# A change to a kernel

A Trainium2 kernel in raw Bass. Each change is traced through the code before it is run; then its result is given, and at the end why.

## The inputs

From the reference program:

~~~python
kernel_name = 'mk_early_fusion_d1_tok_img768_r4_15b259'
~~~

The reference program's inputs, by name, type and shape:

~~~text
x: float32 [32, 224, 224, 3]
txt: float32 [32, 77, 192]
L0_tok_W: float32 [192, 768]
L0_tok_b: float32 [192]
L0_tok_cls_token: float32 [1, 1, 192]
L0_tok_pos_embed: float32 [1, 197, 192]
L0_attn_Wq: float32 [192, 192]
L0_attn_bq: float32 [192]
L0_attn_Wk: float32 [192, 192]
L0_attn_bk: float32 [192]
L0_attn_Wv: float32 [192, 192]
L0_attn_bv: float32 [192]
L0_attn_Wo: float32 [192, 192]
L0_attn_bo: float32 [192]
L0_ffn_Wsc: float32 [192, 4]
L0_ffn_bsc: float32 [4]
L0_ffn_W1c: float32 [4, 192, 768]
L0_ffn_b1c: float32 [4, 768]
L0_ffn_W2c: float32 [4, 768, 192]
L0_ffn_b2c: float32 [4, 192]
L0_ffn_Wsu: float32 [192, 4]
L0_ffn_bsu: float32 [4]
L0_ffn_W1u: float32 [4, 192, 768]
L0_ffn_b1u: float32 [4, 768]
L0_ffn_W2u: float32 [4, 768, 192]
L0_ffn_b2u: float32 [4, 192]
~~~

## The kernel

This version passes the check below. Parts that the changes do not touch are left out, as marked.

~~~python
from contextlib import ExitStack
import numpy as np
import concourse.bass as bass
from concourse import mybir
F32 = mybir.dt.float32
BF16 = mybir.dt.bfloat16
F32R = mybir.dt.float32r
U32 = mybir.dt.uint32
ALU = mybir.AluOpType
ACT = mybir.ActivationFunctionType
AX = mybir.AxisListType
P = 128
B = 32
D = 192
NPATCH, NTXT = 196, 77
S = 1 + NPATCH + NTXT
HEADS, HD = 12, 16
JG, GH, SLOT = 3, 4, 32
IMG1 = 1 + NPATCH - P
TXT1 = P - IMG1
TL = S - 2 * P
NG = B // 4
# ... lines 23 to 28 stand in the diff
FF = 768
NX = 4
# ... lines 31 to 34 left out
UNIT = 9
ROWS = 256
# ... lines 37 to 39 left out
DEPTH = 4
TILES = -(-(CT + UT) // DEPTH) * DEPTH
RN = CT * ROWS
# ... lines 43 to 46 left out
RC = DX + D
# ... lines 48 to 52 left out
KTH = CT
CONSTS = dict(valid=COLS, ids=COLS, away=COLS, seg=NX * COLS, seg9=NX * UNIT, seg96=NX * FLAT, quarter=4, rank=NX, base=2 * NX,
# ... lines 55 to 69 stand in the diff
            return NG - 1
        g, rest = divmod(t - int(lag), 4)
# ... lines 72 to 76 left out
        for use, lag in FINAL.get(t, uses) if uses is STEADY else uses:
# ... lines 78 to 85 left out
        self.new, self.pre, self.mid, self.at, self.fin, self.end = (item(k, t) for k in range(6))
        self.hurried = t >= LAST + 7
        self.tail = {k: item(str(k), t) for k in (0, 1, 7, 8, 9, 10, 11, 12)}
class Routed:
    def __init__(self, sb):
        self.consts = sb("route_consts", [P, CWIDTH])
# ... lines 92 to 95 left out
        self.before = sb("before", [P, P])
        self.ones = sb("ones", [P, P])
        self.ident = sb("ident", [P, P])
        self.by_token = sb("by_token", [P, COLS, NE])
# ... lines 100 to 106 left out
        self.more = sb("more", [P, 2 * NX, KTH])
# ... lines 108 to 117 left out
        self.pad = sb("pad", [P, RW])
# ... lines 119 to 181 left out
def attention(nc, block, sem, H, A, K, rows_d, sorted_d, list_d, out):
    ctx = ExitStack()
    with ctx:
        def sb(name, shape, dt=F32):
            return ctx.enter_context(nc.sbuf_tensor(name, shape, dt))
# ... lines 187 to 190 left out
        ident, by_token, C = K.ident, K.by_token, K.c
        identb = sb("identb", [P, P], BF16)
        masks = sb("masks_f", [P, P])
        tmask_f = sb("tmask_f", [P, TL])
        capped = sb("capped", [P, GH, 2, P])
        tmask = sb("tmask", [P, TL], BF16)
        cosw = sb("cosw", [P, 3, 2 * D])
        sinw = sb("sinw", [P, 3, 2 * D])
# ... lines 199 to 207 stand in the diff
        stat = sb("stat", [P, 4, 2, 6])
        mv = sb("mv", [P, 4, 2, 2])
        veps = sb("veps", [P, 4, 2])
        rstd = sb("rstd", [P, 4, 2])
        xn = sb("xn", [P, 2, D])
        xnT = sb("xnT", [KC + 1, 2, 2 * P])
# ... lines 214 to 221 left out
        Usb = [sb(f"Usb{i}", [P, JG, S]) for i in range(2)]
        rec = sb("rec", [P, 3, HEADS])
# ... lines 224 to 230 stand in the diff
        ropeAt = sb("ropeAt", [P, 2 * D])
        ropeBt = sb("ropeBt", [P, 2 * D])
        rrt = sb("rrt", [P, 2 * HEADS, SLOT])
        QKTt = sb("QKTt", [P, 2 * JG, P])
        Vt = [[sb(f"Vt{i}_{k}", [P, HEADS, SLOT]) for k in range(4)] for i in range(2)]
        UsbT = sb("UsbT", [P, JG, P])
# ... lines 237 to 243 stand in the diff
        z = sb("z", [P, UNIT, 2, NX])
        ez = sb("ez", [P, UNIT, 2, NX])
        total = sb("total", [P, UNIT, 2])
        run_ = sb("run9", [P, NX, UNIT])
        rk = sb("rk9", [P, NX, UNIT])
        posf = sb("posf9", [P, UNIT])
        R = ps("round_banks", [P, 4, 512])
# ... lines 251 to 258 left out
        g_filled = sems("g_filled", 4)
        g_emptied = sems("g_emptied", 4)
        r_filled, r_emptied = sem("r_filled"), sem("r_emptied")
        capped_set, capped_read = sem("capped_set"), sem("capped_read")
        steps = sem("steps")
# ... lines 264 to 269 stand in the diff
        nmax_ready = sem("nmax_ready")
        mrow_in = sems("mrow_in", 2)
        exps, masked = sem("exps"), sem("masked")
        usbt_copied = sem("usbt_copied")
        xn2_ready, xn2t_ready = sem("xn2_ready"), sem("xn2t_ready")
        rows_out = sems("rows_out", 2)
        tails_out = sem("tails_out")
        nobody_set, padded = sem("nobody_set"), sem("padded")
# ... lines 278 to 286 stand in the diff
            return GEN[use, i] % 4
        def nth(use, i):
            return GEN[use, i] // 4 + 1
        def lanes(b):
            return slice(SLOT * (b % 4), SLOT * (b % 4) + TL)
        def tok(k):
            return slice(k * P, (k + 1) * P)
# ... lines 294 to 299 left out
        def _(sp):
            def load_x(b):
                sp.dma_start(xT[b % 2][:], A["xT"][b]).then_inc(x_in[b % 2], 16)
            def load_txt(b):
                sp.dma_start(h[b % 8][IMG1:P, 1, :], A["txt"][b, 0:TXT1, :]).then_inc(txt_in[b % 4], 16)
# ... lines 305 to 390 left out
        def _(pe):
            pe.wait_ge(first_in, 16 * len(first))
            def fill(use, i):
                if nth(use, i) > 1:
                    pe.wait_ge(g_emptied[bank(use, i)], nth(use, i) - 1)
                return G[bank(use, i)]
            def filled(use, i, mm):
                mm.then_inc(g_filled[bank(use, i)], 1)
            def have(use, i):
                pe.wait_ge(g_emptied[bank(use, i)], nth(use, i))
# ... lines 401 to 407 left out
            def embed(b, k):
# ... lines 409 to 411 left out
                cols, m = (slice(0, P), P) if k == 0 else (slice(P, NPATCH + 1), IMG1)
                for c in range(EC):
                    mm = pe.matmul(g[0:m, 0:D], xT[b % 2][:, c, cols], w_emb[:, c, :], start=(c == 0), stop=(c == EC - 1))
                filled(f"E{k}", b, mm)
            def turn_tokens(use, i, src, tiles):
                g = fill(use, i)
                for c in range(2):
                    for k in range(tiles):
                        x = src[:, k, c * KC:(c + 1) * KC] if tiles > 1 else src[:, c * KC:(c + 1) * KC]
                        mm = pe.transpose(g[0:KC, (c * tiles + k) * P:(c * tiles + k + 1) * P], x, ident[:])
                filled(use, i, mm)
            def project(use, i, xTs, w, k, cols):
                g = fill(use, i)
                o = g[:, 0:cols.stop - cols.start]
                pe.matmul(o, xTs[:, 0, tok(k)], w[0:KC + 1, 0, cols], start=True, stop=False)
                filled(use, i, pe.matmul(o, xTs[0:KC, 1, tok(k)], w[0:KC, 1, cols], start=False, stop=True))
            def project_out(b):
# ... lines 429 to 445 stand in the diff
                    for k in range(tiles):
                        x = src[:, k] if tiles > 1 else src[:]
                        mm = pe.transpose(g[:, (n * tiles + k) * P:(n * tiles + k + 1) * P],
                                          x[:, j * GH:(j + 1) * GH, :].rearrange("p h d -> p (h d)"), ident[:])
                filled(use, i, mm)
            def maxs(b, j):
                fill_round(f"M{j}", b)
                q = QKT[b % 3]
                for k, at in ((1, P), (0, 0)):
                    for i in range(GH):
                        rows = slice(SLOT * i, SLOT * (i + 1))
                        mm = pe.matmul(R[:, i, at:at + (k + 1) * P], q[rows, j, tok(k)], q[rows, JG + j, 0:(k + 1) * P],
                                       start=True, stop=True, skip_group_check=True)
                mm.then_inc(r_filled, 1)
            def maxs_tail(b):
# ... lines 461 to 465 left out
                for j in range(JG):
                    for i in range(GH):
                        rows = slice(SLOT * i, SLOT * (i + 1))
                        mm = pe.matmul(R[SLOT * j:SLOT * (j + 1), i, 0:S], q[rows, j, 2 * P:2 * P + SLOT], q[rows, JG + j, 0:S],
                                       start=False, stop=True, skip_group_check=True)
                mm.then_inc(r_filled, 1)
            def scores(b, j):
# ... lines 473 to 476 left out
                for klo, qlo, n, at in ((0, 0, S, 0), (P, P, S - P, S), (2 * P - o, 2 * P, TL, 2 * S - P)):
                    for i in range(GH):
                        rows = slice(SLOT * i, SLOT * (i + 1))
                        mm = pe.matmul(R[:, i, at:at + n], q[rows, JG + j, klo:klo + P], q[rows, j, qlo:qlo + n],
                                       start=True, stop=True, skip_group_check=True)
                mm.then_inc(r_filled, 1)
            def values(b, j):
# ... lines 484 to 486 left out
                for k, (lo, n, at) in enumerate(((0, S, 0), (P, S - P, S), (2 * P, TL, 2 * S - P))):
                    for i in range(GH):
                        v = V[b % 4][:, k, GH * j + i, :] if k < 2 else Vt[b // 4 % 2][b % 4][:, GH * j + i, :]
                        mm = pe.matmul(g[SLOT * i:SLOT * (i + 1), lo:S], v, pt[:, i, at:at + n], start=(k == 0), stop=(k == 2),
# ... lines 491 to 498 left out
            def turn_values(use, i, src, cols):
                g = fill(use, i)
                for j in range(JG):
                    mm = pe.transpose(g[:, j * P:(j + 1) * P], src[:, j, cols], ident[:])
                filled(use, i, mm)
# ... lines 504 to 509 stand in the diff
                    for c in range(3):
                        have(f"KQ{c}", t.mid)
# ... lines 512 to 522 left out
                if t.new is not None:
                    embed(t.new, 1)
                if t.mid is not None:
# ... lines 526 to 532 stand in the diff
                if t.fin is not None:
                    for j in range(JG):
                        have(f"PV{j}", t.fin)
# ... lines 536 to 539 left out
                if t.tail[1] is not None:
                    g = t.tail[1]
                    pe.wait_ge(rrt_ready, g + 1)
                    turn_heads("KQt0", g, rrt, 1, range(0, 4))
# ... lines 544 to 557 stand in the diff
                    have("Vt", t.at // 4)
                    values(t.at, 0)
                if t.tail[0] is not None:
# ... lines 561 to 574 stand in the diff
                if t.mid is not None:
                    maxs_tail(t.mid)
                if t.fin is not None:
# ... lines 578 to 600 stand in the diff
                    turn_heads("KQ1", t.pre, rr, 2, (2, 3))
                if t.mid is not None:
                    pe.wait_ge(nmax_ready, t.mid + 1)
                    g = fill("MT", t.mid)
                    filled("MT", t.mid, pe.transpose(g[:, 0:P], nm[:], ident[:]))
# ... lines 606 to 619 stand in the diff
            act.wait_ge(consts_set, n_set)
            def take(use, i):
                act.wait_ge(g_filled[bank(use, i)], nth(use, i))
                return G[bank(use, i)]
            def emptied(use, i, ins):
                ins.then_inc(g_emptied[bank(use, i)], 1)
            def copy_tokens(use, i, dst, tiles):
                g = take(use, i)
# ... lines 628 to 633 stand in the diff
                act.activation(PT[(JG * b + j) % 2][:], R[:, :, 0:438], ACT.Exp, scale=SCALE).then_inc(exps, 1)
            def attended(b, j):
                g = take(f"PV{j}", b)
# ... lines 637 to 641 left out
            for t in map(Turn, range(TURNS)):
# ... lines 643 to 656 left out
                if t.tail[1] is not None:
                    g = t.tail[1]
                    if g:
                        act.wait_ge(tails_copied, 4 * g)
# ... lines 661 to 670 stand in the diff
                    if t.at >= 2:
                        act.wait_ge(g_filled[bank("UT1", t.at - 2)], nth("UT1", t.at - 2))
# ... lines 673 to 676 left out
                if t.tail[8] is not None and not t.hurried:
                    if t.tail[8]:
                        act.wait_ge(g_filled[bank("WOt", t.tail[8] - 1)], nth("WOt", t.tail[8] - 1))
                    copy_tokens("ATt", t.tail[8], atttT, 1)
                if t.fin is not None:
                    if t.fin:
                        act.wait_ge(g_filled[bank("WO", t.fin - 1)], nth("WO", t.fin - 1))
                    copy_tokens("AT", t.fin, attT, 2)
# ... lines 685 to 694 stand in the diff
                if t.mid is not None:
                    if t.mid:
                        act.wait_ge(mrow_in[(t.mid - 1) % 2], 112 * ((t.mid - 1) // 2 + 1))
                    g = take("MT", t.mid)
                    emptied("MT", t.mid, act.activation(mT[:], g[:, 0:P], ACT.Copy))
                if t.at is not None:
                    weights(t.at, 2)
# ... lines 702 to 707 stand in the diff
                    emptied("Vt", g, ins)
                if t.pre is not None:
                    copy_heads(t.pre, 2)
        @block.gpsimd
        def _(pool):
# ... lines 713 to 715 left out
            pool.memset(K.pad[:, 0:RC + 1], 0.0).then_inc(pad_set, 1)
            pool.memset(K.pad[:, RC + 1:RW], NOWHERE).then_inc(pad_set, 1)
# ... lines 718 to 722 left out
                pool.memset(rr[:, k, HEADS:2 * HEADS, HD:HD + 1], 1.0).then_inc(consts_set, 1)
            pool.memset(rrt[:, HEADS:2 * HEADS, HD:HD + 1], 1.0).then_inc(consts_set, 1)
# ... lines 725 to 733 stand in the diff
                for at in (0, S):
                    pool.affine_select(x[:, :, at:at + P], x[:, :, at:at + P], [[0, GH], [1, P]], ALU.is_ge, 0.0, base=0, channel_multiplier=-1)
                pool.affine_select(x[:, :, 2 * S - P:438], x[:, :, 2 * S - P:438], [[0, GH], [1, TL]], ALU.is_ge, 0.0, base=o,
                                   channel_multiplier=-1).then_inc(masked, 1)
            def rope_add(b, k):
                pool.wait_ge(g_emptied[bank(f"QK{k}", b)], nth(f"QK{k}", b))
                if b and k == 0:
                    pool.wait_ge(g_filled[bank("KQ2", b - 1)], nth("KQ2", b - 1))
# ... lines 742 to 747 left out
            for t in map(Turn, range(TURNS)):
                if t.fin is not None:
                    b = t.fin
                    pool.wait_ge(g_emptied[bank("PV0", b)], nth("PV0", b))
                    pool.wait_ge(g_emptied[bank("PV1", b)], nth("PV1", b))
                    pool.wait_ge(g_emptied[bank("PV2", b)], nth("PV2", b))
                    if b % 4 == 0 and b:
                        pool.wait_ge(g_filled[bank("UTt", b // 4 - 1)], nth("UTt", b // 4 - 1))
# ... lines 756 to 761 left out
                if t.at is not None:
                    causal(t.at, 0)
# ... lines 764 to 771 stand in the diff
                if t.at is not None:
                    causal(t.at, 1)
                if t.pre is not None:
                    rope_add(t.pre, 1)
                    b = t.pre
                    if t.tail[1] is not None:
                        pool.wait_ge(g_emptied[bank("KQt0", t.tail[1])], nth("KQt0", t.tail[1]))
                        pool.wait_ge(g_emptied[bank("KQt1", t.tail[1])], nth("KQt1", t.tail[1]))
                    pool.tensor_copy(QKT[b % 3][:, :, 2 * P:S], QKTt[:, :, lanes(b)]).then_inc(tails_copied, 1)
                if t.tail[0] is not None:
                    g = t.tail[0]
                    pool.wait_ge(g_emptied[bank("QKt", g)], nth("QKt", g))
                    if g:
                        pool.wait_ge(g_filled[bank("KQt1", g - 1)], nth("KQt1", g - 1))
# ... lines 786 to 790 left out
                if n is not None:
                    if n < 2:
                        pool.wait_ge(stage_set, 1)
# ... lines 794 to 799 stand in the diff
                dve.memset(x[:], 1.0).then_inc(consts_set, 1)
# ... lines 801 to 807 stand in the diff
            dve.memset(K.ones[:], 1.0).then_inc(consts_set, 1)
            dve.wait_ge(first_in, 16 * len(first))
            dve.tensor_tensor(base[:], base[:], biasb[:], ALU.add).then_inc(base_set, 1)
            dve.tensor_copy(identb[:], ident[:]).then_inc(consts_set, 1)
            dve.wait_ge(consts_in, 16 * len(loads))
            dve.tensor_copy(tmask[:], tmask_f[:]).then_inc(consts_set, 1)
# ... lines 814 to 821 left out
            for i in range(2):
                for k in range(4):
                    dve.memset(Vt[i][k][lanes(k), :, HD:SLOT], 1.0).then_inc(consts_set, 1)
            dve.wait_ge(consts_set, n_set)
            def take(use, i):
                dve.wait_ge(g_filled[bank(use, i)], nth(use, i))
                return G[bank(use, i)]
            def emptied(use, i, ins):
                ins.then_inc(g_emptied[bank(use, i)], 1)
            def reduce_max(b, j):
                dve.wait_ge(r_filled, RND[f"M{j}", b] + 1)
                if j == 0 and b:
                    dve.wait_ge(g_filled[bank("MT", b - 1)], nth("MT", b - 1))
# ... lines 835 to 838 left out
                dve.tensor_tensor(capped[:], blocks[:, :, 0:3:2, :],
                                  masks[:].rearrange("p (a b k) -> p a b k", a=1, b=1).broadcast_to([P, GH, 2, P]), ALU.add).then_inc(capped_set, 1)
# ... lines 841 to 845 left out
            def aggr(which, n, after):
                dve.wait_ge(steps, after)
                for k in range(n):
                    ins = dve.bn_aggr(mv[:, which, k, :], stat[:, which, k, :])
# ... lines 850 to 855 stand in the diff
            def scale_tail(g):
                if g:
                    dve.wait_ge(g_filled[bank("XTt", g - 1)], nth("XTt", g - 1))
                dve.wait_ge(rstd_ready[LN1T], g + 1)
                scale(LN1T, 0, xnt[:], ht[g % 4][:]).then_inc(xnt_ready, 1)
# ... lines 861 to 875 left out
            cols = lambda u: slice(u * UNIT, (u + 1) * UNIT)
# ... lines 877 to 884 left out
            def choose(u):
# ... lines 886 to 894 left out
                for kind in range(2):
                    ins = dve.tensor_tensor(OH[:, kind, :, cols(u)].rearrange("p e c -> p c e"),
# ... lines 897 to 901 left out
            def position(u):
# ... lines 903 to 911 left out
                emptied("RK", u, dve.tensor_tensor(flat(rk[:]), flat(rk[:]), g[:, 0:n], ALU.add))
# ... lines 913 to 917 left out
                dve.tensor_tensor(K.pos[:, 0, cols(u)], posf[:], C["away"][:, cols(u)], ALU.add).then_inc(pos_ready, 1)
# ... lines 919 to 922 left out
                then(dve.tensor_tensor(K.counts[:, 0:NX], K.cnt[:], C["base"][:, 0:NX], ALU.subtract))
# ... lines 924 to 931 left out
                then(dve.tensor_tensor(K.used[:, 1:NX], K.first[:, 1:NX], K.first[:, 0:NX - 1], ALU.subtract))
# ... lines 933 to 940 stand in the diff
                    dve.wait_ge(late_set, n_late)
# ... lines 942 to 952 stand in the diff
                if t.end is not None:
                    b = t.end
                    dve.wait_ge(g_emptied[bank("WO", b)], nth("WO", b))
                    stats(LN2, 0, h[b % 8][:, 0, :])
                    aggr(LN2, 2, stats(LN2, 1, h[b % 8][:, 1, :]))
                if t.tail[9] is not None:
                    g = t.tail[9]
                    dve.wait_ge(g_emptied[bank("WOt", g)], nth("WOt", g))
# ... lines 961 to 969 left out
                if t.end is not None:
# ... lines 971 to 978 stand in the diff
                    b = t.new
                    g = take("E1", b)
                    emptied("E1", b, dve.tensor_tensor(h[b % 8][0:IMG1, 1, :], g[0:IMG1, 0:D], base[0:IMG1, 1, :], ALU.add))
                    dve.wait_ge(g_emptied[bank("E0", b)], nth("E0", b))
                    stats(LN1, 0, h[b % 8][:, 0, :])
                    dve.wait_ge(txt_in[b % 4], 16 * (b // 4 + 1))
                    dve.wait_ge(g_emptied[bank("E1", b)], nth("E1", b))
# ... lines 986 to 992 left out
                if t.new is not None:
                    b = t.new
                    if t.pre is not None:
                        dve.wait_ge(g_filled[bank("X", t.pre)], nth("X", t.pre))
                    dve.wait_ge(rstd_ready[LN1], b + 1)
                    scale(LN1, 0, xn[:, 0, :], h[b % 8][:, 0, :])
                    scale(LN1, 1, xn[:, 1, :], h[b % 8][:, 1, :]).then_inc(xn_ready, 1)
                if t.fin is not None:
                    b = t.fin
                    if b:
                        dve.wait_ge(g_filled[bank("AT", b - 1)], nth("AT", b - 1))
# ... lines 1004 to 1011 left out
                if t.tail[9] is not None:
# ... lines 1013 to 1020 stand in the diff
                    dve.wait_ge(r_filled, RND["T", b] + 1)
                    rows = slice(0, JG * SLOT)
                    dve.tensor_reduce(nm[rows, 36:40], R[rows, :, 0:S], AX.X, ALU.max, negate=True).then_inc(r_emptied, 1)
                    x = nm[:, 0:36].rearrange("p (h r) -> p h r", r=3)
                    dve.wait_ge(r_emptied, 4 * b + 3)
                    dve.wait_ge(capped_read, JG * b + JG)
# ... lines 1027 to 1047 stand in the diff
                if t.tail[12] is not None and not (t.hurried and t.tail[12] == NG - 2):
                    position(t.tail[12])
# ... lines 1050 to 1062 left out
class Tile:
# ... lines 1064 to 1068 left out
    def before(self, k):
# ... lines 1070 to 1097 left out
def tiles(eng, body, load_last, finish):
# ... lines 1099 to 1109 left out
def experts(nc, block, sem, H, A, K, rows_d, sorted_d, list_d, out):
    ctx = ExitStack()
    with ctx:
        def sb(name, shape, dt=F32):
            return ctx.enter_context(nc.sbuf_tensor(name, shape, dt))
# ... lines 1115 to 1119 left out
        T = sb("T", [P, NX])
# ... lines 1121 to 1146 left out
        L = sb("L", [P, TILES * 4])
# ... lines 1148 to 1152 left out
        base = [sb(f"base_rows{i}", [P, 2, D]) for i in range(DEPTH)]
# ... lines 1154 to 1381 left out
        def _(pe):
            def turn(t):
# ... lines 1384 to 1390 left out
                for k in range(2):
                    pe.transpose(xt_ps[:, k * P:(k + 1) * P], x[:, k, 0:P], eye[:])
                    mm = pe.transpose(xt_ps[:, ROWS + k * P:ROWS + (k + 1) * P], x[:, k, D - P:D], eye[:])
                mm.then_inc(xt_filled, 1)
            def up(t):
                for f in range(FC):
# ... lines 1397 to 1405 left out
                    for k, (w, cols, x) in enumerate(products):
                        mm = pe.matmul(h_ps[f % 3][:, 0:ROWS], w[t.par][:, cols], x, start=(k == 0), stop=(k == len(products) - 1))
                    mm.then_inc(h_filled, 1)
            def down(t, k):
# ... lines 1410 to 1414 left out
                for f in range(FC):
                    mm = pe.matmul(y_ps[t.par][:, k * D:(k + 1) * D], Gl[t.par][:, f, k * P:(k + 1) * P],
# ... lines 1417 to 1487 left out
        def _(dve):
# ... lines 1489 to 1521 left out
            def turned(t):
                dve.wait_ge(xh_ready, t.n + 1)
                dve.tensor_tensor(XL[t.par][:], xt_ps[:, 0:ROWS], XH[t.par][:, 0:ROWS], ALU.subtract)
                low, high, cols = slice(0, D - P), slice(D - P, P), slice(ROWS, 2 * ROWS)
# ... lines 1526 to 1538 left out
            def add_rest(t):
# ... lines 1540 to 1545 left out
                for k in range(2):
                    rest = base[t.i][:, k, :] if t.based() else x[:, k, DX:RC]
                    by = x[:, k, RC:RC + 1] if t.sorted() or t.both() else L[:, bass.ds(t.n * 4 + 2 * k, 1)]
                    ins = dve.scalar_tensor_tensor(Y[t.i][:, k, :], Yb[t.i][:, k, :], by, rest, ALU.mult, ALU.add)
# ... lines 1550 to 1559 left out
            def take(k):
                dve.wait_ge(counted, k + 1)
                done(dve.tensor_scalar(gain[:], cnt_ps, float(CAP), step[:, 0:1], ALU.is_ge, ALU.mult))
                dve.tensor_scalar(step[:], step[:], 0.5, None, ALU.mult)
                done(dve.tensor_tensor(T[:], T[:], gain[:], ALU.add))
# ... lines 1565 to 1598 left out
                done(dve.tensor_tensor(rk[:], rk[:], by_e(C["base"][:, NX:2 * NX]), ALU.add))
# ... lines 1600 to 1605 left out
                done(dve.tensor_tensor(counts[:, 0:NX], K.cnt[:], C["base"][:, 0:NX], ALU.subtract))
# ... lines 1607 to 1663 left out
def build(nc, A, out):
    ctx = ExitStack()
    with ctx:
        K = Routed(lambda name, shape, dt=F32: ctx.enter_context(nc.sbuf_tensor(name, shape, dt)))
        sem = lambda name: ctx.enter_context(nc.semaphore(name))
        H = Handed(sem)
        rows_d = nc.dram_tensor("rows_d", [B, S, RC], F32).ap()
        sorted_d = nc.dram_tensor("sorted_d", [NX * RN + ROWS, RW], F32).ap()
        list_d = nc.dram_tensor("list_d", [ROWS + NX * RN, 2], F32).ap()
        block = ctx.enter_context(nc.Block())
# ... lines 1674 to 1680 stand in the diff
    x = a["x"].reshape(B, side, pp, side, pp, 3).transpose(0, 5, 2, 4, 1, 3).reshape(B, EC, P, NPATCH)
    xT = np.zeros((B, P, EC, NPATCH + 1), np.float32)
    xT[:, :, :, 1:] = x.transpose(0, 2, 1, 3)
# ... lines 1684 to 1692 left out
    tiles = lambda t: np.ascontiguousarray(np.tile(t, (1, 2)).reshape(3, P, 2 * D).transpose(1, 0, 2)).astype(np.float32)
    o["cosw"], o["sinw"] = tiles(cos), tiles(sin)
# ... lines 1695 to 1699 left out
    o["biasb"] = np.ascontiguousarray(bias.reshape(2, P, D).transpose(1, 0, 2))
    o["w_emb"] = np.ascontiguousarray(a["L0_tok_W"].T.reshape(EC, P, D).transpose(1, 0, 2))
    def chunks(w, bias):
# ... lines 1703 to 1711 stand in the diff
    valid = ~tail | (lane % SLOT < TL)
    ids = np.where(tail, (4 * u + lane // SLOT) * S + 2 * P + lane % SLOT, (4 * u + at // 2) * S + at % 2 * P + lane)
    c = dict(valid=valid, ids=np.where(valid, ids, 0), away=np.where(valid, 0.0, AWAY), seg=np.tile(col > 0, (P, NX)),
             seg9=np.tile(np.arange(UNIT) > 0, (P, NX)), seg96=np.tile(np.arange(FLAT) > 0, (P, NX)),
             quarter=lane // SLOT == np.arange(4)[None, :], rank=np.tile(NX - np.arange(NX), (P, 1)),
             base=np.tile(np.concatenate([RN * np.arange(NX), ROWS + RN * np.arange(NX)]), (P, 1)), kth=np.tile(ROWS * np.arange(KTH), (P, 1)),
# ... lines 1718 to 1742 left out
~~~

## The check

Each version is built for the chip and then run in the instruction-level simulator with its race detector on. The run must end, and the outputs must be finite and agree with the reference within bounds. A version can fail by a data race, a semaphore race, a deadlock, NaN or inf, wrong values, a read of memory that it has not written, or a refusal by the build. The simulator fills memory that was never written with NaN and refuses most reads of bytes that still belong to an earlier tile.

## Change 1, to the kernel above

~~~diff
--- before.py
+++ after.py
@@ -23,6 +23,7 @@
 KC = 96
 EC = 6
 EPS = 1e-5
+DV = D + 8
 BIG = -1e30
 SCALE = 0.25
 NE = 8
@@ -55,15 +56,15 @@
               kth=KTH, tile=TILES, rows=TILES, lane=1, one=2 * NX)
 CWIDTH = sum(CONSTS.values())
 STEADY = [("PV1", 4), ("PV2", 4), ("E0", 0), ("X", 1), ("E1", 0), ("V0", 1), ("QK0", 1), ("UT0", 4), ("UT1", 4), ("QK1", 1),
-          ("KQt0", "1"), ("KQt1", "1"), ("X2", 5), ("V1", 1), ("PV0", 3), ("XTt", "0"), ("ATt", "8"), ("RTt", "10"), ("UTt", "7"),
-          ("AT", 4), ("RT", 5), ("RK", "12"), ("QKt", "0"), ("X2t", "9"), ("KQ0", 1), ("KQ1", 1), ("MT", 2), ("Vt", "0"), ("KQ2", 1), ("WO", 4),
+          ("KQt0", "1"), ("KQt1", "1"), ("V1", 1), ("PV0", 3), ("XTt", "0"), ("ATt", "8"), ("UTt", "7"),
+          ("AT", 4), ("RK", "12"), ("QKt", "0"), ("KQ0", 1), ("KQ1", 1), ("MT", 2), ("Vt", "0"), ("KQ2", 1), ("WO", 4),
           ("WOt", "8")]
 ROUNDS = [("M0", 2), ("S0", 3), ("M1", 2), ("S1", 3), ("M2", 2), ("T", 2), ("S2", 3)]
 TURNS = 4 * (NG - 1) + 12 + 1
 LAST = 4 * (NG - 1)
 HURRIED = {"8": LAST + 7, "9": LAST + 8, "10": LAST + 8, "11": LAST + 9, "12": LAST + 9}
 FINAL = {LAST + 7: [use for use in STEADY if use[0] not in ("ATt", "WO", "WOt")] + [("ATt", "8"), ("WO", 4), ("WOt", "8")],
-         LAST + 8: [("RK", "12"), ("X2", 5), ("X2t", "9"), ("RT", 5), ("RTt", "10")]}
+         LAST + 8: [("RK", "12")]}
 def item(lag, t):
     if isinstance(lag, str):
         if HURRIED.get(lag) == t:
@@ -199,9 +200,13 @@
         base = sb("base", [P, 2, D])
         biasb = sb("biasb", [P, 2, D])
         w_emb = sb("w_emb", [P, EC, D])
-        w_qkv = sb("w_qkv", [P, 2, 3 * D])
-        w_o = sb("w_o", [P, 2, D])
-        w_r = sb("w_r", [P, 2, NE])
+        w_qkv = sb("w_qkv", [P, 2, 3 * D + NE])
+        w_o = sb("w_o", [P, 2, DV])
+        w_oT = sb("w_oT", [KC, 2, 2 * KC + 1])
+        w_r = sb("w_r", [P, 3, NE])
+        w_rc = sb("w_rc", [KC, 2, NE])
+        std = sb("std", [P, 2, 2])
+        stdt = sb("stdt", [P, 1])
         minus_half = sb("minus_half", [P, 2])
         xT = [sb(f"xT{i}", [P, EC, NPATCH + 1]) for i in range(2)]
         h = [sb(f"h{i}", [P, 2, D]) for i in range(8)]
@@ -224,7 +229,6 @@
         att = sb("att", [P, 2, D])
         attT = sb("attT", [KC + 1, 2, 2 * P])
         xn2 = [sb(f"xn2{i}", [P, 2, DX]) for i in range(2)]
-        x2T = sb("x2T", [KC + 1, 2, 2 * P])
         ht = [sb(f"ht{i}", [P, D]) for i in range(4)]
         xnt = sb("xnt", [P, D])
         xntT = sb("xntT", [KC + 1, 2, P])
@@ -237,7 +241,6 @@
         attt = sb("attt", [P, D])
         atttT = sb("atttT", [KC + 1, 2, P])
         xn2t = sb("xn2t", [P, DX])
-        x2tT = sb("x2tT", [KC + 1, 2, P])
         nobody = sb("nobody", [P, RN * 2 // P])
         stage = K.stage
         mx = sb("mx", [P, UNIT, 2])
@@ -264,6 +267,9 @@
         var_ready = sems("var_ready", 4)
         veps_ready = sems("veps_ready", 4)
         rstd_ready = sems("rstd_ready", 4)
+        std_ready, stdt_ready = sem("std_ready"), sem("stdt_ready")
+        summed, centred, folded, router_set = sem("summed"), sem("centred"), sem("folded"), sem("router_set")
+        scores_in, scores_added, scores_done = sem("scores_in"), sem("scores_added"), sem("scores_done")
         xn_ready, xnt_ready = sem("xn_ready"), sem("xnt_ready")
         rr_ready, rrt_ready = sem("rr_ready"), sem("rrt_ready")
         tails_copied = sem("tails_copied")
@@ -278,9 +284,9 @@
         z_ready, e_ready, oh_ready, pos_ready = sem("z_ready"), sem("e_ready"), sem("oh_ready"), H.pos_ready
         stage_set, pad_set = sem("stage_set"), sem("pad_set")
         first = ((w_emb, "w_emb"), (base, "base"), (biasb, "biasb"), (ident, "ident"))
-        loads = ((w_qkv, "w_qkv"), (cosw, "cosw"), (sinw, "sinw"), (masks, "masks"), (tmask_f, "tmask"))
-        later = ((w_o, "w_o"), (w_r, "w_r"), (K.before, "before"), (K.consts, "rconsts"))
-        n_set = 4 + 6 + 2 + 2 + 8 + 3 + 1
+        loads = ((w_r, "w_r"), (w_oT, "w_oT"), (w_qkv, "w_qkv"), (cosw, "cosw"), (sinw, "sinw"), (masks, "masks"), (tmask_f, "tmask"))
+        later = ((w_o, "w_o"), (K.before, "before"), (K.consts, "rconsts"))
+        n_set = 4 + 4 + 2 + 2 + 8 + 3 + 1
         n_late = 3
         LN1, LN2, LN1T, LN2T = range(4)
         def bank(use, i):
@@ -429,17 +435,21 @@
                 have("AT", b)
                 g = fill("WO", b)
                 for k in range(2):
-                    o = g[:, k * D:(k + 1) * D]
+                    o = g[:, k * DV:(k + 1) * DV]
                     pe.matmul(o, attT[:, 0, tok(k)], w_o[0:KC + 1, 0, :], start=True, stop=False)
                     mm = pe.matmul(o, attT[0:KC, 1, tok(k)], w_o[0:KC, 1, :], start=False, stop=True)
                 filled("WO", b, mm)
-            def route(use, i, xTs, tiles):
-                g = fill(use, i)
-                for k in range(tiles):
-                    o = g[:, k * NE:(k + 1) * NE]
-                    pe.matmul(o, xTs[:, 0, tok(k)], w_r[0:KC + 1, 0, :], start=True, stop=False)
-                    mm = pe.matmul(o, xTs[0:KC, 1, tok(k)], w_r[0:KC, 1, :], start=False, stop=True)
-                filled(use, i, mm)
+            def sum_router():
+                for c in range(2):
+                    mm = pe.matmul(R[0:KC, 0, 0:NE], K.ones[0:KC, 0:KC], w_r[0:KC, c, :], start=(c == 0), stop=(c == 1))
+                mm.then_inc(summed, 1)
+            def fold_router():
+                pe.wait_ge(centred, 2)
+                for c, cols in enumerate((slice(0, KC + 1), slice(KC + 1, 2 * KC + 1))):
+                    for k in range(2):
+                        mm = pe.matmul(R[0:cols.stop - cols.start, 1, c * NE:(c + 1) * NE], w_oT[:, k, cols], w_rc[:, k, :],
+                                       start=(k == 0), stop=(k == 1), skip_group_check=True)
+                mm.then_inc(folded, 1)
             def turn_heads(use, i, src, tiles, groups):
                 g = fill(use, i)
                 for n, j in enumerate(groups):
@@ -504,6 +514,10 @@
             for t in map(Turn, range(TURNS)):
                 if t.t == 2:
                     pe.wait_ge(later_in, 16 * len(later))
+                if t.t == 1:
+                    fold_router()
+                if t.t == 2:
+                    pe.wait_ge(router_set, 2)
                 if t.hurried and t.tail[12] is not None:
                     rank(t.tail[12])
                 if t.mid is not None:
@@ -526,7 +540,9 @@
                     maxs(t.mid, 1)
                 if t.pre is not None:
                     have("X", t.pre)
-                    project("V0", t.pre, xnT, w_qkv, 0, slice(2 * D, 3 * D))
+                    if t.pre == 0:
+                        pe.wait_ge(centred, 3)
+                    project("V0", t.pre, xnT, w_qkv, 0, slice(2 * D, 3 * D + NE))
                     project("QK0", t.pre, xnT, w_qkv, 0, slice(0, 2 * D))
                 if t.at is not None:
                     scores(t.at, 1)
@@ -544,14 +560,8 @@
                     turn_heads("KQt1", g, rrt, 1, range(4, 6))
                 if t.mid is not None:
                     maxs(t.mid, 2)
-                if t.end is not None:
-                    pe.wait_ge(xn2_ready, t.end + 1)
-                    turn_tokens("X2", t.end, xn2[t.end % 2], 2)
-                if t.hurried and t.tail[9] is not None:
-                    pe.wait_ge(xn2t_ready, t.tail[9] + 1)
-                    turn_tokens("X2t", t.tail[9], xn2t, 1)
                 if t.pre is not None:
-                    project("V1", t.pre, xnT, w_qkv, 1, slice(2 * D, 3 * D))
+                    project("V1", t.pre, xnT, w_qkv, 1, slice(2 * D, 3 * D + NE))
                 if t.at is not None:
                     have("V0", t.at)
                     have("V1", t.at)
@@ -561,14 +571,12 @@
                     if t.t == 0:
                         pe.wait_ge(consts_in, 16 * len(loads))
                         pe.wait_ge(consts_set, n_set)
+                        sum_router()
                     pe.wait_ge(xnt_ready, t.tail[0] + 1)
                     turn_tokens("XTt", t.tail[0], xnt, 1)
                 if t.tail[8] is not None and not t.hurried:
                     have("UTt", t.tail[8])
                     turn_tokens("ATt", t.tail[8], attt, 1)
-                if t.tail[10] is not None and not t.hurried:
-                    have("X2t", t.tail[10])
-                    route("RTt", t.tail[10], x2tT, 1)
                 if t.tail[7] is not None:
                     pe.wait_ge(usbt_copied, 4 * t.tail[7] + 4)
                     turn_values("UTt", t.tail[7], UsbT, slice(0, P))
@@ -578,23 +586,14 @@
                     have("UT0", t.fin)
                     have("UT1", t.fin)
                     turn_tokens("AT", t.fin, att, 2)
-                if t.end is not None:
-                    have("X2", t.end)
-                    route("RT", t.end, x2T, 2)
                 if t.hurried and t.tail[8] is not None:
                     have("UTt", t.tail[8])
                     turn_tokens("ATt", t.tail[8], attt, 1)
-                if t.hurried and t.tail[10] is not None:
-                    have("X2t", t.tail[10])
-                    route("RTt", t.tail[10], x2tT, 1)
                 if t.tail[12] is not None and not t.hurried:
                     rank(t.tail[12])
                 if t.tail[0] is not None:
                     have("XTt", t.tail[0])
                     project("QKt", t.tail[0], xntT, w_qkv, 0, slice(0, 2 * D))
-                if t.tail[9] is not None and not t.hurried:
-                    pe.wait_ge(xn2t_ready, t.tail[9] + 1)
-                    turn_tokens("X2t", t.tail[9], xn2t, 1)
                 if t.pre is not None:
                     pe.wait_ge(rr_ready, 2 * t.pre + 2)
                     turn_heads("KQ0", t.pre, rr, 2, (0, 1))
@@ -606,14 +605,14 @@
                 if t.at is not None:
                     scores(t.at, 2)
                 if t.tail[0] is not None:
-                    project("Vt", t.tail[0], xntT, w_qkv, 0, slice(2 * D, 3 * D))
+                    project("Vt", t.tail[0], xntT, w_qkv, 0, slice(2 * D, 3 * D + NE))
                 if t.pre is not None:
                     turn_heads("KQ2", t.pre, rr, 2, (4, 5))
                 if t.fin is not None:
                     project_out(t.fin)
                 if t.tail[8] is not None:
                     have("ATt", t.tail[8])
-                    project("WOt", t.tail[8], atttT, w_o, 0, slice(0, D))
+                    project("WOt", t.tail[8], atttT, w_o, 0, slice(0, DV))
         @block.scalar
         def _(act):
             act = nc.scalar
@@ -628,6 +627,10 @@
                 emptied(use, i, act.activation(dst[0:KC, :, :], g[0:KC, 0:2 * tiles * P].rearrange("p (c t) -> p c t", c=2), ACT.Copy))
             def copy_values(use, i, k):
                 g = take(use, i)
+                if k == 0:
+                    act.wait_ge(std_ready, i + 1)
+                col = UNIT * (i // 4) + 2 * (i % 4) + k
+                act.activation(by_token[:, col, :], g[:, D:DV], ACT.Copy, scale=std[:, i % 2, k:k + 1]).then_inc(scores_in, 1)
                 emptied(use, i, act.activation(V[i % 4][:, k, :, 0:HD], g[:, 0:D].rearrange("p (h d) -> p h d", d=HD), ACT.Copy))
             def weights(b, j):
                 act.wait_ge(r_filled, RND[f"S{j}", b] + 1)
@@ -661,10 +664,6 @@
                     for use, lo, n in (("KQt0", 0, 4), ("KQt1", 4, 2)):
                         src = take(use, g)
                         emptied(use, g, act.activation(QKTt[:, lo:lo + n, :], src[:, 0:n * P].rearrange("p (j t) -> p j t", t=P), ACT.Copy))
-                if t.end is not None:
-                    if t.end:
-                        act.wait_ge(g_filled[bank("RT", t.end - 1)], nth("RT", t.end - 1))
-                    copy_tokens("X2", t.end, x2T, 2)
                 if t.pre is not None:
                     copy_values("V1", t.pre, 1)
                 if t.at is not None:
@@ -685,10 +684,6 @@
                 if t.hurried and t.tail[8] is not None:
                     act.wait_ge(g_filled[bank("WOt", t.tail[8] - 1)], nth("WOt", t.tail[8] - 1))
                     copy_tokens("ATt", t.tail[8], atttT, 1)
-                if t.tail[9] is not None:
-                    if t.tail[9]:
-                        act.wait_ge(g_filled[bank("RTt", t.tail[9] - 1)], nth("RTt", t.tail[9] - 1))
-                    copy_tokens("X2t", t.tail[9], x2tT, 1)
                 if t.pre is not None:
                     copy_heads(t.pre, 0)
                     copy_heads(t.pre, 1)
@@ -702,6 +697,8 @@
                 if t.tail[0] is not None:
                     g = t.tail[0]
                     src = take("Vt", g)
+                    act.wait_ge(stdt_ready, g + 1)
+                    act.activation(by_token[:, UNIT * g + UNIT - 1, :], src[:, D:DV], ACT.Copy, scale=stdt[:]).then_inc(scores_in, 1)
                     for k in range(4):
                         ins = act.activation(Vt[g % 2][k][lanes(k), :, 0:HD],
                                              src[lanes(k), 0:D].rearrange("p (h d) -> p h d", d=HD), ACT.Copy)
@@ -725,9 +722,21 @@
             pool.wait_ge(consts_set, n_set)
             def root(which, i, n):
                 pool.wait_ge(var_ready[which], i + 1)
+                if i and which in (LN1, LN1T):
+                    pool.wait_ge(std_ready if which == LN1 else stdt_ready, i)
                 pool.tensor_scalar(veps[:, which, 0:n], mv[:, which, 0:n, 1], EPS, None, ALU.add).then_inc(veps_ready[which], 1)
                 pool.wait_ge(veps_ready[which], i + 1)
                 pool.tensor_tensor(rstd[:, which, 0:n], veps[:, which, 0:n], minus_half[:, 0:n], ALU.pow).then_inc(rstd_ready[which], 1)
+            def root_std(b):
+                if b >= 2:
+                    pool.wait_ge(g_emptied[bank("V1", b - 2)], nth("V1", b - 2))
+                pool.wait_ge(rstd_ready[LN1], b + 1)
+                pool.tensor_tensor(std[:, b % 2, :], veps[:, LN1, :], rstd[:, LN1, :], ALU.mult).then_inc(std_ready, 1)
+            def root_stdt(g):
+                if g:
+                    pool.wait_ge(g_emptied[bank("Vt", g - 1)], nth("Vt", g - 1))
+                pool.wait_ge(rstd_ready[LN1T], g + 1)
+                pool.tensor_tensor(stdt[:], veps[:, LN1T, 0:1], rstd[:, LN1T, 0:1], ALU.mult).then_inc(stdt_ready, 1)
             def causal(b, j):
                 x, o = PT[(JG * b + j) % 2], SLOT * (b % 4)
                 pool.wait_ge(exps, JG * b + j + 1)
@@ -764,8 +773,10 @@
                 send(t.t, 1)
                 if t.t == 0:
                     root(LN1T, 0, 1)
+                    root_stdt(0)
                 if t.new is not None:
                     root(LN1, t.new, 2)
+                    root_std(t.new)
                 if t.pre is not None:
                     rope_add(t.pre, 0)
                 send(t.t, 2)
@@ -794,6 +805,7 @@
                     prepare(pool, K, H, n)
                 if t.t % 4 == 3 and (t.t + 1) // 4 < NG:
                     root(LN1T, (t.t + 1) // 4, 1)
+                    root_stdt((t.t + 1) // 4)
         @block.vector
         def _(dve):
             for x in V:
@@ -801,7 +813,7 @@
             for i in range(2):
                 for k in range(4):
                     dve.memset(Vt[i][k][:], 0.0).then_inc(vt_zeroed, 1)
-            for x in (xnT, attT, x2T, xntT, atttT, x2tT):
+            for x in (xnT, attT, xntT, atttT):
                 dve.memset(x[KC:KC + 1, :, :], 1.0).then_inc(consts_set, 1)
             dve.memset(UsbT[:], 1.0).then_inc(consts_set, 1)
             dve.memset(minus_half[:], -0.5).then_inc(consts_set, 1)
@@ -850,6 +862,18 @@
                 ins.then_inc(var_ready[which], 1)
             def scale(which, k, dst, src):
                 return dve.tensor_scalar(dst, src, mv[:, which, k, 0:1], rstd[:, which, k:k + 1], ALU.subtract, ALU.mult)
+            added = finished = 0
+            def col_of(b):
+                return UNIT * (b // 4) + 2 * (b % 4)
+            def add_scores(x, more):
+                nonlocal added
+                added += 1
+                dve.tensor_tensor(x, more, x, ALU.add).then_inc(scores_added, 1)
+            def finish_scores(x, by):
+                nonlocal finished
+                finished += 1
+                dve.wait_ge(scores_added, added)
+                dve.scalar_tensor_tensor(x, x, by, w_r[:, 2, :], ALU.mult, ALU.add).then_inc(scores_done, 1)
             def norm_tail(g):
                 dve.wait_ge(tail_in[g % 4], 64 * (g // 4 + 1))
                 return stats(LN1T, 0, ht[g % 4][:])
@@ -933,8 +957,17 @@
             for t in map(Turn, range(TURNS)):
                 if t.t == 0:
                     aggr(LN1T, 1, norm_tail(0))
+                if t.t == 0:
+                    dve.wait_ge(summed, 1)
+                    for c in range(2):
+                        dve.scalar_tensor_tensor(w_rc[:, c, :], R[0:KC, 0, 0:NE], -1.0 / D, w_r[0:KC, c, :], ALU.mult, ALU.add).then_inc(centred, 1)
+                    dve.wait_ge(centred, 2)
+                    dve.tensor_copy(w_qkv[0:KC, :, 3 * D:3 * D + NE], w_rc[:]).then_inc(centred, 1)
                 if t.t == 2:
                     dve.wait_ge(later_in, 16 * len(later))
+                    dve.wait_ge(folded, 1)
+                    for c in range(2):
+                        dve.tensor_copy(w_o[0:KC + 1 - c, c, D:DV], R[0:KC + 1 - c, 1, c * NE:(c + 1) * NE]).then_inc(router_set, 1)
                     for kind in range(2):
                         dve.tensor_copy(K.meta[:, kind, :, 1], C["ids"]).then_inc(late_set, 1)
                     dve.tensor_copy(K.cnt[:], C["base"][:, 0:NX]).then_inc(late_set, 1)
@@ -942,11 +975,16 @@
                 if t.end is not None:
                     b = t.end
                     g = take("WO", b)
-                    x = h[b % 8][:].rearrange("p t d -> p (t d)")
-                    emptied("WO", b, dve.tensor_tensor(x, g[:, 0:2 * D], x, ALU.add))
+                    o = g[:, 0:2 * DV].rearrange("p (t d) -> p t d", d=DV)
+                    dve.wait_ge(scores_in, 2 * b + 2 + b // 4 + 1)
+                    add_scores(by_token[:, col_of(b):col_of(b) + 2, :], o[:, :, D:DV])
+                    x = h[b % 8][:]
+                    emptied("WO", b, dve.tensor_tensor(x, o[:, :, 0:D], x, ALU.add))
                 if t.tail[9] is not None:
                     g = take("WOt", t.tail[9])
                     x = ht[t.tail[9] % 4]
+                    dve.wait_ge(scores_in, 9 * t.tail[9] + 1)
+                    add_scores(by_token[:, UNIT * t.tail[9] + UNIT - 1, :], g[:, D:DV])
                     emptied("WOt", t.tail[9], dve.tensor_tensor(x[:], g[:, 0:D], x[:], ALU.add))
                 if t.mid is not None:
                     reduce_max(t.mid, 0)
@@ -971,8 +1009,9 @@
                     b = t.end
                     if b >= 2:
                         dve.wait_ge(rows_out[b % 2], stored(b - 2))
-                        dve.wait_ge(g_filled[bank("X2", b - 2)], nth("X2", b - 2))
                     dve.wait_ge(rstd_ready[LN2], b + 1)
+                    for k in range(2):
+                        finish_scores(by_token[:, col_of(b) + k, :], rstd[:, LN2, k:k + 1])
                     scale(LN2, 0, xn2[b % 2][:, 0, :], h[b % 8][:, 0, :])
                     scale(LN2, 1, xn2[b % 2][:, 1, :], h[b % 8][:, 1, :]).then_inc(xn2_ready, 1)
                 if t.new is not None:
@@ -1013,8 +1052,8 @@
                     g = t.tail[9]
                     if g:
                         dve.wait_ge(tails_out, 192 * g)
-                        dve.wait_ge(g_filled[bank("X2t", g - 1)], nth("X2t", g - 1))
                     dve.wait_ge(rstd_ready[LN2T], g + 1)
+                    finish_scores(by_token[:, UNIT * g + UNIT - 1, :], rstd[:, LN2T, 0:1])
                     scale(LN2T, 0, xn2t[:], ht[g % 4][:]).then_inc(xn2t_ready, 1)
                 if t.mid is not None:
                     b = t.mid
@@ -1027,21 +1066,12 @@
                     dve.tensor_tensor(x[:, :, 2], x[:, :, 1], x[:, :, 2], ALU.min).then_inc(nmax_ready, 1)
                 if t.hurried and t.tail[12] == NG - 2:
                     position(t.tail[12])
-                if t.tail[10] is not None:
-                    g = take("RTt", t.tail[10])
-                    emptied("RTt", t.tail[10], dve.tensor_copy(by_token[:, UNIT * t.tail[10] + UNIT - 1, :], g[:, 0:NE]))
                 if t.tail[7] is not None:
                     if t.tail[7]:
                         dve.wait_ge(g_filled[bank("ATt", t.tail[7] - 1)], nth("ATt", t.tail[7] - 1))
                     divide("UTt", t.tail[7], 2, attt[:])
-                if t.end is not None:
-                    g = take("RT", t.end)
-                    c = UNIT * (t.end // 4) + 2 * (t.end % 4)
-                    emptied("RT", t.end, dve.tensor_copy(by_token[:, c:c + 2, :].rearrange("p c e -> p (c e)"), g[:, 0:2 * NE]))
                 if t.tail[10] is not None:
-                    dve.wait_ge(g_emptied[bank("RTt", t.tail[10])], nth("RTt", t.tail[10]))
-                    if t.hurried:
-                        dve.wait_ge(g_emptied[bank("RT", t.end)], nth("RT", t.end))
+                    dve.wait_ge(scores_done, finished)
                     soften(t.tail[10])
                 if t.tail[11] is not None:
                     choose(t.tail[11])
@@ -1674,7 +1704,7 @@
         attention(nc, block, sem, H, A, K, rows_d, sorted_d, list_d, out)
         experts(nc, block, sem, H, A, K, rows_d, sorted_d, list_d, out)
     return nc
-IN_NAMES = ["xT", "txt", "ident", "masks", "tmask", "cosw", "sinw", "base", "biasb", "w_emb", "w_qkv", "w_o", "w_r", "rconsts", "before", "experts"]
+IN_NAMES = ["xT", "txt", "ident", "masks", "tmask", "cosw", "sinw", "base", "biasb", "w_emb", "w_qkv", "w_o", "w_oT", "w_r", "rconsts", "before", "experts"]
 def layout(I):
     a = {k: np.asarray(v) for k, v in I.items()}
     side, pp = 14, 16
@@ -1703,9 +1733,15 @@
         c = np.zeros((P, 2, w.shape[1]), np.float32)
         c[:KC, 0], c[:KC, 1], c[KC, 0] = w[:KC], w[KC:], bias
         return c
-    o["w_qkv"] = chunks(np.concatenate([a[f"L0_attn_W{k}"] for k in "qkv"], 1), np.concatenate([a[f"L0_attn_b{k}"] for k in "qkv"]))
-    o["w_o"] = chunks(a["L0_attn_Wo"], a["L0_attn_bo"])
-    o["w_r"] = chunks(np.concatenate([a["L0_ffn_Wsc"], a["L0_ffn_Wsu"]], 1), np.concatenate([a["L0_ffn_bsc"], a["L0_ffn_bsu"]]))
+    pad = lambda w: np.pad(w, [(0, 0)] * (w.ndim - 1) + [(0, NE)])
+    o["w_qkv"] = pad(chunks(np.concatenate([a[f"L0_attn_W{k}"] for k in "qkv"], 1), np.concatenate([a[f"L0_attn_b{k}"] for k in "qkv"])))
+    o["w_o"] = pad(chunks(a["L0_attn_Wo"], a["L0_attn_bo"]))
+    wo = a["L0_attn_Wo"]
+    o["w_oT"] = np.ascontiguousarray(np.concatenate([wo[:KC], a["L0_attn_bo"][None], wo[KC:]], 0).T.reshape(2, KC, 2 * KC + 1).transpose(1, 0, 2))
+    w_r, b_r = (np.concatenate([a[f"L0_ffn_{x}{k}"] for k in "cu"], -1) for x in ("Ws", "bs"))
+    o["w_r"] = np.zeros((P, 3, NE), np.float32)
+    o["w_r"][:KC, 0:2] = w_r.reshape(2, KC, NE).transpose(1, 0, 2)
+    o["w_r"][:, 2] = b_r
     lane, col = np.arange(P)[:, None], np.arange(COLS)[None, :]
     u, at = col // UNIT, col % UNIT
     tail = at == UNIT - 1
~~~

### Trace

1. Inventory by hunk.
 - Constants: DV = 200. STEADY loses X2, RTt, RT, X2t; FINAL[36] keeps only RK.
 - SBUF: w_qkv becomes 584 columns, w_o 200, w_r [P,3,8]. w_oT, w_rc, std, stdt are added. x2T and x2tT go.
 - Nine new semaphores. `loads` and `later` are regrouped; n_set counts 4 row memsets, not 6.
 - PE: WO stride DV, sum_router on R bank 0, fold_router on bank 1, V0/V1/Vt 200 columns wide, route and the X2 turns removed.
 - ACT: by_token writes from V0/V1/Vt with std scale; x2 copies removed.
 - Pool: root gains waits; root_std and root_stdt are added.
 - DVE: centring, folding, add_scores, finish_scores; RT copies removed.
 - Host: w_oT, padding, w_r with a replicated bias.

2. Is the algebra equal? LN2 scores are rstd2·(x − mean)·W + b. With W' = W minus its column mean, (x − mean)W = xW'. Here x = h + att·Wo + bo, and hW' = std1·(xn·W'), because the mean part vanishes. std is `veps * rstd`, the square root of veps. `K.ones[0:KC, 0:KC]` against two 96-row chunks gives the sum over all 192 rows on each of 96 partitions, and -1.0 / D times that plus w_r is W'. The last step `x * by + w_r[:, 2, :]` adds the bias. The algebra holds.

3. Layout of w_oT. The host concatenates 96 rows of Wo, bo and 96 rows, a (193,192) array; transposed and reshaped it is [96,2,193], with element [p,k,m] = row m, column 96k+p. w_rc[p,k] is W'[96k+p], so summing over k gives Wo·W'. Slice 0:97 puts bo·W' on row 96, where attT holds 1.0; slice 97:193 fills chunk 1. The copies take `0:KC + 1 - c`, which is 97 then 96 rows. In w_qkv, row 96 of the new columns is the host's zero pad, so no bias is added. Correct.

4. PSUM accumulation in fold_router. c=0 runs start at k=0 and ends at k=1; then c=1 starts in the same bank, clearing bits but not data, as the Trainium skill's PSUM page says. The c=0 group is already complete, so it loses nothing. sum_router is one group in another bank.

5. Could R collide with the round traffic? R rounds begin with mid = 0 at turn 2. PE waits `router_set, 2` at its top, and DVE reads bank 1 before incrementing it. DVE reads bank 0 after `summed, 1`; fold waits `centred, 2`. No other R user exists at turns 0 and 1, so every PE/DVE pair is ordered.

6. Startup deadlock? DVE turn 0 waits `summed`. PE before that does E0 and E1 on fresh ring banks, then consts_in and consts_set. DVE has passed consts_set n_set before its loop. DVE turn 2 waits `folded`, issued at the top of PE turn 1. n_set falls by 2 for exactly the two removed memsets. No cycle.

7. Vt in PE turn 0 reads w_qkv columns 576:584, but `centred, 3` is waited only at turn 1 when pre == 0. Is Vt(0) unordered against the DVE copy? PE turn 0 waits `xnt_ready, t.tail[0] + 1` first. That increment is on scale_tail(0), which needs rstd_ready[LN1T], and hence the aggr(LN1T) that stands just before the centring block. The call line is left out, but it must follow that aggr; the centring block follows aggr directly within turn 0, so the call falls after it. DVE is a strict FIFO and the skill's semaphore increments fire on completion; a later DVE instruction completing covers the copy, as with xn's first half under xn_ready. Ordered, though by an indirect route.

8. w_o: the DMA fills all 200 columns; DVE waits later_in before writing 192:200; PE waits later_in and router_set at turn 2. WO first occurs at turn 4.

9. Pool state. root_std(b) reads veps and rstd after `rstd_ready[LN1], b + 1`; root(LN1,b) waits std_ready b before overwriting veps. std slot b%2 is rewritten after V1(b-2) is emptied: for b=2, V1(0) is emptied in turn 1. ACT's by_token read of std stands ahead of the instruction carrying that increment. stdt for g=1, at turn 3, waits Vt(0) from turn 0. b=31 waits V1(29), turn 30. None waits forward.

10. scores_in counts. ACT turn 0: Vt(0) gives 1; turn 1: 3; turn 4: V0(3), V1(3) give 9, then Vt(1) gives 10; turn 5: 12. DVE asks 3 for b=0, 9 for b=3, 12 for b=4, 72 for b=31; tails ask 9g+1: 1, 10, 64. Each is exact, and one in-order engine makes all the increments.

11. DVE in-place updates. add_scores increments scores_added; finish_scores waits for the running count `added`, closing the same-engine read-after-write. `nonlocal` finds the counters in the enclosing function. WO uses 400 columns in one bank, and each tensor_tensor has one PSUM input. The emptied increment sits on the h add, after the scores add. soften waits `scores_done, finished`; at hurried turn 36, end 31 and tail 7 both finish earlier in the same turn.

12. Generation order against PE order. Steady PE fills: PV1, PV2, E0, X, E1, V0, QK0, UT0, UT1, QK1, KQt, V1, PV0, XTt, ATt, UTt, AT, RK, QKt, KQ0, KQ1, MT, Vt, KQ2, WO, WOt. This agrees with STEADY. Turn 35 moves ATt behind AT, but RK is absent there (35−12 is not a multiple of 4). At 36 only RK(6) remains. Removing uses makes the use four places back the same or an older one, so no fill waits on later work.

13. Removed waits. X2 filled b-2 guarded xn2 against a PE reader that is gone; rows_out still guards the DMA reader. The same holds for xn2t with tails_out. No printed line still names X2, RT, X2t or RTt, and none uses x2T or x2tT.

14. Operands and space. ACT scale is a [P,1] fp32 SBUF pointer, which the ScalarE page allows. All DVE inputs start at partition 0. SBUF falls: 3072 bytes leave, about 1788 arrive. The total semaphore count cannot be formed. The DMA loops over loads and later are left out; the printed waits all use len().

15. Numerics: the new scores round differently, near 1e-6 relative, so only a near tie in routing could flip. That remains a small risk.

16. Weighing: no printed line yields a fault. The riskiest access is Vt(0)'s read of the fresh router columns, closed by `pe.wait_ge(xnt_ready, t.tail[0] + 1)` and DVE order. The forecast is a pass; the residue is routing ties and the hidden load lines.

Verdict before the run: it passes the check (chance of passing: 82 in 100).

### Result

The version passed the check. It also gave the right result on a Trainium2 chip.

## Why change 1 passed

A near version failed with a data race:

~~~text
PsumBankConflict: PSUM bank conflict (core 0): PE WRITE(round_banks) and the earlier DVE READ(round_banks) both use PSUM bank 1, partitions 0-31, and nothing orders them: the earlier instruction is DVE instruction #60 and engine PE is only synchronized with DVE instructions through #58.
Prior Instruction I-10957 : DVE TensorCopy out=[dt.float32@w_o_set+392:[[400, 96], [1, 8]]] in=[dt.float32@round_banks_set+520:[[2048, 96], [1, 8]]]  update:S[router_set]++1
[cut]
~~~

From that version to this one:

~~~diff
--- before.py
+++ after.py
@@ -517,5 +517,5 @@
                 if t.t == 1:
                     fold_router()
-                if t.t == 3:
+                if t.t == 2:
                     pe.wait_ge(router_set, 2)
                 if t.hurried and t.tail[12] is not None:
~~~

The change borrows `round_banks` for the router fold: `fold_router()` writes `R[..., 1, ...]` in turn 1, and DVE copies it into `w_o[..., D:DV]` in turn 2. The rounds take the same banks back in turn 2, because M0 has lag 2, and `maxs(0, 0)` writes `R[:, i, ...]` for i = 0 to 3. Bank 1 is therefore the tightest point. It is kept right by `if t.t == 2:` followed by `pe.wait_ge(router_set, 2)`, ahead of every round. Each of DVE's two copies adds one to `router_set`, so the wait covers both reads.

The near version waited only at `t.t == 3`. That is still before the first WO in turn 4, so the `w_o` data stayed safe, but the turn 2 rounds did not. The message names the read as the c = 1 copy: output offset 392 = 200 + 192, input offset 520 = 512 + 8, update on `router_set`. PE was synchronized with DVE only through #58, and the read is #60. The PE write is likely the i = 1 matmul of `maxs(0, 0)`; for that write the message names only the tensor, the bank and partitions 0-31.

The rule comes from the message and the PSUM page: two engines' accesses to one bank and quadrant must be ordered, whatever the addresses.

The trace in hindsight. The forecast was right. Step 5 decided it: it put the first round in turn 2 and closed the bank 1 reuse with `router_set, 2`, the very wait that the near version moved.

The recount agrees: nine semaphores, 1788 bytes arriving against 3072 leaving, and `scores_in` at 1, 3, 9, 10, 12, 64 and 72.

Step 7 rested on the left-out call of `scale_tail(0)`, though the wait inside it forces that call after `aggr(LN1T, 1, ...)`. Step 14 left the semaphore total open, and step 15's error of 1e-6 was a guess. The passing result settles the build's limits, the hidden load loops and the routing ties for the tested inputs.

To carry over. When a setup computation borrows PSUM banks that a pipeline later uses, find the first turn in which the pipeline writes each bank, and check that the writer waits by then for every borrowed read, not merely before the first use of the copied data.
